# A change to a kernel

A Trainium2 kernel in Tile. Each change is traced through the code before it is run; then its result is given, and at the end why.

## The inputs

From the reference program:

~~~python
kernel_name = 'mk_cond_seq_d1_seqx_r2_4bd396'
~~~

The reference program's inputs, by name, type and shape:

~~~text
x: float32 [8, 1024, 512]
cond_1024: float32 [8, 512]
L0_cond_Wqkv: float32 [512, 1536]
L0_cond_Wproj: float32 [512, 512]
L0_cond_bproj: float32 [512]
L0_cond_W1: float32 [512, 2048]
L0_cond_b1: float32 [2048]
L0_cond_W2: float32 [2048, 512]
L0_cond_b2: float32 [512]
L0_cond_g1: float32 [512]
L0_cond_be1: float32 [512]
L0_cond_g2: float32 [512]
L0_cond_be2: float32 [512]
L0_cond_Wada: float32 [512, 3072]
L0_cond_bada: float32 [3072]
~~~

## The kernel

This version passes the check below. Parts that the changes do not touch are left out, as marked.

~~~python
from contextlib import ExitStack
import concourse.bass as bass
import concourse.tile as tile
from concourse import mybir
from concourse.bass import ts
from concourse.masks import make_causal_mask, make_identity
from concourse._compat import with_exitstack
F32 = mybir.dt.float32
BF16 = mybir.dt.bfloat16
AF = mybir.ActivationFunctionType
ALU = mybir.AluOpType
AX = mybir.AxisListType
# ... lines 13 to 36 left out
):
    nc = tc.nc
    B, T, D = x.shape
    HD = W1.shape[1]
    P = 128
    hd = D // H
    scale = float(hd) ** -0.5
    TB = 512
    NTT = TB // P
    NHALF = T // TB
    NC = D // P
# ... lines 48 to 50 left out
    NQ = HD // D
    HB = D // 2
    RING = 9
    const = ctx.enter_context(tc.tile_pool(name="const", bufs=1))
    wp = ctx.enter_context(tc.tile_pool(name="wp", bufs=RING))
    kvp = ctx.enter_context(tc.tile_pool(name="kvp", bufs=3))
    act = ctx.enter_context(tc.tile_pool(name="act", bufs=2))
    xrp = ctx.enter_context(tc.tile_pool(name="xrp", bufs=1))
    pp = ctx.enter_context(tc.tile_pool(name="pp", bufs=1))
    rowp = ctx.enter_context(tc.tile_pool(name="rowp", bufs=1))
    tmp = ctx.enter_context(tc.tile_pool(name="tmp", bufs=2))
    small = ctx.enter_context(tc.tile_pool(name="small", bufs=2))
    kept = ctx.enter_context(tc.tile_pool(name="kept", bufs=1, space=bass.MemoryType.DRAM))
    ps_st = ctx.enter_context(tc.tile_pool(name="ps_st", bufs=1, space=PSUM))
    ps_po = ctx.enter_context(tc.tile_pool(name="ps_po", bufs=1, space=PSUM))
    ps_l = ctx.enter_context(tc.tile_pool(name="ps_l", bufs=1, space=PSUM))
    ctx.enter_context(tc.manual_schedule())
    blocks = [(b, h) for b in range(B) for h in range(NHALF)]
    NB = len(blocks)
    now = {"PE": 0.0, "DVE": 0.0, "ACT": 0.0, "POOL": 0.0}
    written, left = {}, {}
    shape = [None]
    pool_spans = []
    NEVER = float("inf")
    SYNC, PIPE, SWITCH, TABLE = 100, 250, 150, 1283
# ... lines 76 to 81 stand in the diff
            t = max(t, written.get(k, 0.0))
        for k in writes:
            t = max(t, left.get(k, 0.0))
        return t
    def note(engine, ns, reads=(), writes=(), port=False):
        start = max(now[engine], due(reads, writes))
# ... lines 88 to 93 stand in the diff
            del pool_spans[:-16]
        for k in reads:
            left[k] = max(left.get(k, 0.0), end + SYNC)
        for k in writes:
            written[k] = end + SYNC
        return end
    def note_pe(ns, form, reads=(), writes=()):
        now["PE"] = max(now["PE"], due(reads, writes))
        if shape[0] != form:
            shape[0] = form
            now["PE"] += SWITCH
        note("PE", ns, reads)
        spent[0] += ns
        for k in writes:
            written[k] = now["PE"] + PIPE
    def note_act(ns, func, reads=(), writes=()):
        if func is not None and table[0] != func:
            table[0] = func
            ns += TABLE
        note("ACT", ns, reads, writes)
    def exp_table():
        if table[0] != "exp":
            nc.scalar.preload_act_table_set("natural_log_exp_and_others")
    def sooner(reads, writes, dve, act):
        t = due(reads, writes)
        return "DVE" if max(now["DVE"], t) + dve <= max(now["ACT"], t) + act else "ACT"
    margin = [1500]
    def either(out, a, b, op, reads, writes):
# ... lines 122 to 125 left out
        t = due(reads, writes)
        if max(now["DVE"], t) + on_dve + margin[0] < max(now["POOL"], t) + on_pool:
# ... lines 128 to 135 left out
    def bank_at():
        free = [left.get(("l", i), 0.0) for i in range(3) if not live[i]]
        return min(free, default=NEVER)
    def lin_bank():
        i = min(
            (i for i in range(3) if not live[i]),
            key=lambda i: left.get(("l", i), 0.0),
# ... lines 143 to 145 left out
    def copy_out(dst, bank, src, writes=(), last=True):
        key = ("l", bank)
        if sooner([key], writes, 690, 585) == "DVE":
            nc.vector.tensor_copy(dst, src)
            note("DVE", 690, [key], writes)
        else:
            nc.scalar.copy(dst, src)
            note_act(585, None, [key], writes)
        live[bank] = not last
    def combine_out(out, bank, src, other, reads=(), writes=(), op=ALU.add, last=True):
# ... lines 156 to 161 left out
            nc.tensor.matmul(
                ps[r, :], lhsT[:, r], rhs, start=start, stop=stop, skip_group_check=True
            )
        n = 1
        for d in rhs.shape[1:]:
            n *= d
        note_pe(2 * COLUMN * n, "columns", reads, [] if bank is None else [("l", bank)])
    MM = 853
    TR = 108
    def rows_of(w, i, k):
        r0 = (i * NC + k) * P
        return w[r0 : r0 + P, :]
    def quarter(w, i, kh, fh):
        r0, f0 = kh * HB, i * D + fh * HB
        if w is W2:
            r0, f0 = kh * (HD // 2) + i * HB, fh * HB
        return w[r0 : r0 + HB, f0 : f0 + HB].rearrange("(k p) n -> p k n", p=P)
    def mlp_steps(n):
        return [("u", n, i) for i in range(NQ)] + [("d", n, part) for part in range(4)]
    plan = {
        -1: [("mod", 1), ("turn",), ("mod", 0), ("sums", "k", 0), ("at", 0)]
        + [("load_xa", 1), ("sums", "q", 0), ("k", 0), ("norm_a", 1), ("q", 0), ("columns",)]
        + [("sums", "v", 0), ("at", 1), ("v", 0)],
# ... lines 185 to 217 stand in the diff
    def source_of(step):
        kind = step[0]
        if kind == "u":
            return W1, step[-1]
        if kind == "proj":
            return Wproj, 0
        return column_source[kind]
    ORDER = ("A11", "A12", "S2", "S1", "S3", "S4", "A22")
    DOWN_ORDER = (("A11", "S1"), ("S4", "A12"), ("S2",), ("S3", "A22"))
    AT = {"A11": (0, 0), "A12": (1, 0), "A22": (1, 1)}
    FULL = {"A11": (0, 0), "A12": (1, 0), "A21": (0, 1), "A22": (1, 1)}
    RAW = ((0, 0), (1, 0), (0, 1), (1, 1))
    GATES = {"a": (2, bproj), "m": (5, None)}
    def raw_step(step):
        return step[0] in ("k", "q", "v") and step[1] == 0
    def pieces_of(step):
        kind = step[0]
        if kind == "mod" and step[1] < 2:
            return []
        if kind == "mod":
            return [(Wada, step[1], kh, fh) for kh, fh in RAW]
        if kind == "gates":
            return [(Wada, GATES[step[1]][0], kh, fh) for kh, fh in RAW]
        if kind == "beside":
            return pieces_of(step[1])
        if kind == "proj" and step[1] not in plain_proj:
            return [(Wproj, 0, *AT[a]) if a in AT else (Wproj, 0, a) for a in ORDER]
        if kind == "proj":
# ... lines 246 to 260 left out
    order = [at for w in range(-1, NB + 1) for step in plan[w] for at in pieces_of(step)]
    costs = {"at": 16 * TR, "mt": 16 * TR, "gates": 4 * MM, "mod": 4 * MM}
    costs["at"] = 0
    costs.update({kind: 14 * MM for kind in ("k", "q", "v", "u", "proj")})
    def planned_time(w):
        parts = sum(8 * MM * len(DOWN_ORDER[step[2]]) for step in plan[w] if step[0] == "d")
        return parts + sum(costs.get(step[0], 0) for step in plan[w])
    ring, used, taken = [], set(), [0]
    queue_free = [0.0]
    def fetch(upto=NEVER):
        while len(ring) < min(len(order), upto) and (len(ring) < RING or len(ring) - RING in used):
# ... lines 272 to 276 left out
            w = wp.tile([P, D], F32, tag="w", name=f"w_{i}")
            if len(at) == 4:
                nc.sync.dma_start(w.rearrange("p (k n) -> p k n", n=HB), quarter(*at))
            elif is_sum:
# ... lines 281 to 284 left out
            queue_free[0] = max(queue_free[0], now["PE"]) + 450
# ... lines 286 to 303 left out
    def row_tile(name):
        return tmp.tile([P, NTT, D], F32, tag="hat", name=name, bufs=1)
    def load_x(n):
        b, h = blocks[n]
# ... lines 308 to 321 left out
    for i in (1, 0):
        ada[i] = act.tile([P, NC, TB], F32, tag="hT", name=f"ada_{i}", bufs=NQ)
        for kh in range(2):
            nc.sync.dma_start(
                ada[i][:, 2 * kh : 2 * kh + 2, :],
                Wada[kh * HB : (kh + 1) * HB, i * D : (i + 1) * D].rearrange("(k p) n -> p k n", p=P),
            )
    cond_act = tmp.tile([P, TB], F32, tag="top", name="cond_act", bufs=1)[:B, :]
# ... lines 330 to 334 left out
    for some in row_sets:
        count = sum(n for _, n in some)
        rows = tmp.tile([P, TB], F32, tag="y", name=f"rows_{first_row}")[:count, :P]
        r0 = 0
        for v, n in some:
            engine = nc.sync if row_tiles else nc.scalar
            engine.dma_start(rows[r0 : r0 + n, :], v.rearrange("(c p) -> c p", p=P))
# ... lines 342 to 377 left out
    def modulation(i):
        at = [] if i in ada else take(4)
# ... lines 380 to 398 left out
        flat = small.tile([P, P], F32, tag="flat", name=f"flat_{i}", bufs=1)
# ... lines 400 to 407 left out
        if i in NORMS:
# ... lines 409 to 413 left out
            nc.vector.scalar_tensor_tensor(gain, grown, 1.0, spread(o_g), ALU.add, ALU.mult)
            nc.vector.scalar_tensor_tensor(shift, grown, 1.0, spread(o_b), ALU.add, ALU.mult)
            nc.vector.tensor_tensor(shift, shift, spread(O_BADA + shift_at * NC), ALU.add)
# ... lines 417 to 427 left out
    def gates(kind):
        i, bias = GATES[kind]
        at = take(4)
        part = {kf: halves(j) for kf, j in zip(RAW, at)}
        b_gate = tmp.tile([P, D], F32, tag="y", name=f"b_gate_{kind}")[:B, :]
        nc.sync.dma_start(b_gate, bada[i * D : (i + 1) * D].unsqueeze(0).to_broadcast([B, D]))
        if bias is not None:
            b_out = tmp.tile([P, D], F32, tag="y", name=f"b_out_{kind}")[:B, :]
            nc.sync.dma_start(b_out, bias.unsqueeze(0).to_broadcast([B, D]))
# ... lines 437 to 455 left out
        for name, row in made:
            kept_rows[name] = kept.tile([B, D], F32, tag=f"kept_{name}", name=f"kept_{name}")
            nc.sync.dma_start(kept_rows[name], row)
    def gate_broadcasts(b, kind):
        for name in [name for name in (f"g{kind}", f"gb{kind}") if name in kept_rows]:
            row = rowp.tile([P, D], F32, tag=f"row{name}", name=f"row_{name}_{b}")
            nc.sync.dma_start(row, kept_rows[name][b : b + 1, :].to_broadcast([P, D]))
# ... lines 463 to 465 left out
        at = sum(1 for other in jobs if other[2]) if first else len(jobs)
        jobs.insert(at, (job, reads, first))
    def run_jobs(everything=False):
        while jobs and (
            everything or (now["DVE"] <= now["PE"] and due(jobs[0][1]) <= now["PE"])
# ... lines 471 to 473 left out
    def run_transfers(everything=False):
        while transfers and (
            everything or max(queue_free[0], transfers[0][0]) <= now["PE"]
        ):
            ready, transfer = transfers.pop(0)
            queue_free[0] = max(queue_free[0], now["PE"], ready) + 700
            transfer()
    pool_jobs = []
    def run_pool_jobs(everything=False):
        while pool_jobs and (
            everything or (now["POOL"] <= now["PE"] and due(pool_jobs[0][1]) <= now["PE"])
# ... lines 485 to 493 left out
    def run_excursions(limit=None):
        n = len(excursions) if limit is None else min(limit, len(excursions))
        for _ in range(n):
            excursions.pop(0)[0]()
    def hurry():
        while jobs and due(jobs[0][1]) <= now["PE"] + 500:
            jobs.pop(0)[0]()
        while excursions and due(excursions[0][1]) <= now["PE"] + 500:
            excursions.pop(0)[0]()
    hats, last_rows = {}, []
    def normalize(tiles, key, sources):
        for t in range(NTT):
            written["hat", key, t] = NEVER
# ... lines 507 to 510 left out
        def statistics(t):
            st = small.tile([P, nc.vector.BN_STATS_DIM], F32, tag="st", name=f"st_{key}_{t}")
# ... lines 513 to 525 left out
        def apply():
            rows = row_tile(f"xh_{key}") if key[0] == "m" else None
            for t, xt in enumerate(tiles):
                xh = xt if rows is None else rows[:, t, :]
                if key == "a0" and t % 2:
                    nc.vector.tensor_scalar(
                        xh, xt, rstd[:, t : t + 1], offset[:, t : t + 1], ALU.mult, ALU.add
# ... lines 533 to 543 left out
    def normalize_tile(xt, key, t, source):
        mv = small.tile([P, 2], F32, tag="mv1", name=f"mv_{key}_{t}")
        rstd = small.tile([P, 1], F32, tag="rstd1", name=f"rstd_{key}_{t}")
        offset = small.tile([P, 1], F32, tag="offset1", name=f"offset_{key}_{t}")
        st = small.tile([P, nc.vector.BN_STATS_DIM], F32, tag="st", name=f"st_{key}_{t}")
# ... lines 549 to 555 left out
        written["hat", key, t] = NEVER
# ... lines 557 to 575 left out
    def turn_rows(key, tiles, xm):
        squares = xm.rearrange("p c (j r) -> p (c j) r", r=P)
        there = kept.tile([D, TB], F32, tag=f"turned_{int(key[1:]) % 2}", name=f"turned_{key}")
        def turn(t):
# ... lines 580 to 583 left out
            if t == NTT - 1:
                ready = now["DVE"] + SYNC
                for a in range(P // SQ):
                    transfers.append((ready, lambda a=a: put(a)))
                transfers.append((ready + 5000, get))
# ... lines 589 to 593 left out
        def get():
            nc.sync.dma_start(xm, there.rearrange("(c p) n -> p c n", p=P))
            written["spread", key] = queue_free[0] + 5000
        written["spread", key] = NEVER
        for t in range(NTT):
            add_job(lambda t=t: turn(t), [("hat", key, t)])
    def modulated(key, gain, shift, b, guards):
        for t in ("B11", "B21", "B22", "T1", "T2", "T3", "T4"):
            written[key, t] = NEVER
# ... lines 603 to 619 left out
        at = {t: (key, t) for t in part}
# ... lines 621 to 624 left out
        for c in range(NC):
# ... lines 626 to 629 left out
            elif turned is None:
# ... lines 631 to 644 left out
            if on_dve:
                nc.vector.tensor_scalar(
                    xm[:, c, :], from_ps, gain[:, c, b : b + 1], shift[:, c, b : b + 1],
                    ALU.mult, ALU.add,
# ... lines 649 to 652 left out
                    xm[:, c, :], from_ps, AF.Identity,
                    bias=shift[:, c, b : b + 1], scale=gain[:, c, b : b + 1],
                )
                note_act(780, None, [held], writes)
            if turned is None and not rows_turned:
                live[bank] = False
            if c == 1:
                nc.vector.tensor_tensor(part["T1"], part["T1"], part["B11"], ALU.subtract)
                note("DVE", 700, [at["B11"], at["T1"]], [at["T1"]], port=True)
        nc.vector.tensor_tensor(part["T2"], part["B22"], part["T1"], ALU.subtract)
        note("DVE", 700, [at["B22"], at["T1"]], [at["T2"]], port=True)
        for out, a, b in (("T3", "T2", "B11"), ("T4", "B21", "T2")):
            if turned is None:
                either(part[out], part[a], part[b], ALU.subtract, [at[a], at[b]], [at[out]])
            else:
                nc.vector.tensor_tensor(part[out], part[a], part[b], ALU.subtract)
                note("DVE", 700, [at[a], at[b]], [at[out]], port=True)
    def accumulate(pairs, reads=(), close=True):
        yield reads, [BANK]
        bank = lin_bank()
        for i, (lhsT, rhs) in enumerate(pairs):
            if i:
                yield [], []
            matmul(banks[bank], lhsT, rhs, i == 0, close and i == len(pairs) - 1, reads, bank)
        return bank
    qTs, kTs, vs = {}, {}, {}
    projected, valued = set(), set()
    xm_of, hTs, hidden = {}, {}, set()
    SUMS = (("S1", "A21", "A22", ALU.add), ("S2", "S1", "A11", ALU.subtract),
            ("S3", "A11", "A21", ALU.subtract), ("S4", "A12", "S2", ALU.subtract))
    LABEL = {id(Wqkv): "qkv", id(W1): "up", id(W2): "down", id(Wproj): "proj"}
    def keep(w, i, a, piece):
        at = kept.tile([P, D], F32, tag=f"kept_{LABEL[id(w)]}_{i}_{a}", name=f"kept_{LABEL[id(w)]}_{i}_{a}")
        kept_sums[id(w), i, a] = at
        nc.sync.dma_start(at, piece)
    def weight_sums(step, part):
        w, i = source_of(step)
        stage = act.tile([P, NC, TB], F32, tag="hT", name=f"sums_{step[0]}_{i}", bufs=NQ)
        got = {"A11": part[0, 0], "A12": part[1, 0], "A21": part[0, 1], "A22": part[1, 1]}
        for j, (out, a, b, op) in enumerate(SUMS):
            got[out] = stage[:, j, :].rearrange("p (k n) -> p k n", n=HB)
            nc.gpsimd.tensor_tensor(got[out], got[a], got[b], op)
            keys = [("sums", *step, x) for x in (a, b)]
            note("POOL", 1290, keys, [("sums", *step, out)])
            keep(w, i, out, stage[:, j, :])
        return got
    IN_PLACE = (("A22", "A21", "A22", ALU.add, "S1"), ("A21", "A11", "A21", ALU.subtract, "S3"),
                ("A11", "A22", "A11", ALU.subtract, "S2"), ("A12", "A12", "A11", ALU.subtract, "S4"))
    def preparation():
        todo = [(Wproj, 0)] + [(w, i) for w in (W1, W2) for i in range(NQ)]
        loaded = []
        def load(w, i):
            stage = act.tile([P, NC, TB], F32, tag="hT", name=f"prep_{LABEL[id(w)]}_{i}", bufs=NQ)
# ... lines 706 to 710 left out
            loaded.append((w, i, got, now["PE"] + 12000))
        load(*todo.pop(0))
        while loaded:
# ... lines 714 to 716 left out
            if (w is W2, i) == (True, 0):
                written["prepared up"] = 0.0
# ... lines 719 to 724 left out
    def run_preparation(everything=False):
        while prepared[0] is not None:
            if not everything and (
                now["PE"] < prepared[0][1] or min(now["POOL"], now["DVE"]) > now["PE"]
# ... lines 729 to 732 left out
            except StopIteration:
                prepared[0] = None
                written["prepared"] = 0.0
    summed = {}
    def sum_weights(step):
        at = take(4)
        part = {kf: halves(j) for kf, j in zip(RAW, at)}
        w = weight_sums(step, part)
        w.update({a: part[kf] for a, kf in AT.items()})
        summed[step] = at, w
    tail_key = [None]
    def strassen(step, x, dest, target, row, done, put=None, after={}):
        name = "_".join(map(str, step))
# ... lines 746 to 753 left out
        def product(a, t, bank=None):
            start = bank is None
            reads = [(x, t)] + ([("sums", *step, a)] if raw and a[0] == "S" else [])
            for i in range(2):
                for k in range(2):
                    if i + k:
                        yield [], []
                    elif start:
# ... lines 762 to 780 left out
        def place(f, t, bank, other=None, reads=(), last=True):
            if put is not None:
                put(f, t, bank, blocks_of(bank), other, reads, last)
            elif other is None:
# ... lines 785 to 787 left out
        def partial(kind):
            return tmp.tile([P, 2, HB], F32, tag=kind, name=f"{kind}_{name}", bufs=1)
        k1, k2, k4 = "p1", "u2", "u4"
        a = yield from product("A11", "B11")
        p1 = partial("p1")
        copy_out(p1, a, blocks_of(a), [k1], last=False)
        before = tail_key[0]
        early = written.get(before, 0.0) == NEVER
        if early:
            a = yield from product("A12", "B21", a)
            place(0, 0, a)
        b = yield from product("S2", "T2")
        if written.get(before, 0.0) == NEVER:
            yield [before], []
        u2 = partial("u2")
        combine_out(u2, b, blocks_of(b), p1, [k1], [k2])
        if not early:
            a = yield from product("A12", "B21", a)
            place(0, 0, a)
        c = yield from product("S1", "T1")
        u4 = partial("u4")
        combine_out(u4, c, blocks_of(c), u2, [k2], [k4], last=False)
        d = yield from product("S3", "T3")
        place(1, 1, d, u4, [k4], last=False)
        key = ("tail", *step)
        def tail():
            yield from product("S4", "B22", c)
            place(0, 1, c, u2, [k2])
            yield from product("A22", "T4", d)
            place(1, 0, d, u2, [k2])
            if raw:
                release(*at)
            written[key] = 0.0
            done()
# ... lines 822 to 830 stand in the diff
            f"a{n}",
            lambda f, t: dst[:, half(f, 2), half(t, HB)],
            (tag, n),
            False,
            done,
        )
    def project_v(step):
        n = step[1]
        yield [("free for v", n)], []
        def valued_now():
            valued.add(n)
            written["v done", n] = 0.0
        v = kvp.tile([P, NTT, D], F32, tag="v", name=f"v_{n}", bufs=2)
        vs[n] = v
        yield from strassen(
            step,
            f"a{n}",
            lambda f, t: v[:, half(t, 2), half(f, HB)],
            ("v", n),
            True,
            valued_now,
        )
    residual, stored = {}, {}
    y_count, y_keys = [0], {}
# ... lines 855 to 859 left out
    LANDING = 10000
    def add_to(xt, other, reads, writes, op=ALU.add):
        either(xt, xt, other, op, [*reads, *writes], writes)
    def half_sums(n, t):
# ... lines 864 to 867 left out
        if t == "T1":
# ... lines 869 to 873 left out
            for other in ("B11", "B21", "B22"):
                written[key, other] = 0.0
            for other in ("T2", "T3", "T4"):
                written[key, other] = NEVER
        part = xm_of[key]
        if t == "T2":
            part[t] = tmp.tile([P, 2, HB], F32, tag="t2", name=f"t2_{n}", bufs=1)
# ... lines 881 to 884 left out
    def project_half(n):
        yield [("attended", n)], []
        half_sums(n, "T2")
        for other in ("B11", "B21", "B22"):
            written[f"p{n}", other] = written["att", n]
        for t in range(NTT):
            xt_job = lambda t=t: add_to(
                residual[n][:, t, :], gate_rows["gba"], [("row", "gba")], [("xr", n, t)]
            )
            pool_jobs.append((xt_job, [("xr", n, t)]))
        def put(f, t, bank, ps, other, reads, last):
            c = half(f, HB)
            y = tmp.tile([P, 2, HB], F32, tag="y", name=f"y_{n}_{f}_{t}", bufs=2)
            ky = y_key("proj", True)
# ... lines 899 to 904 left out
            add_to(residual[n][:, half(t, 2), c], y, [ky], [("xr", n, 2 * t), ("xr", n, 2 * t + 1)])
        def done():
            run_pool_jobs(True)
            normalize([residual[n][:, t, :] for t in range(NTT)], f"m{n}", [("xr", n, t) for t in range(NTT)])
            written["normal", n] = 0.0
        after = {"B11": lambda: half_sums(n, "T3"), "B21": lambda: half_sums(n, "T4")}
        yield from strassen(("proj", n), f"p{n}", None, None, True, done, put, after)
    def project_out(n):
        at = take(NC)
# ... lines 914 to 916 left out
        for t, xt in enumerate(tiles):
            xt_job = lambda t=t, xt=xt: add_to(xt, gate_rows["gba"], [("row", "gba")], [("xr", n, t)])
            pool_jobs.append((xt_job, [("xr", n, t)]))
        last = n == NB - 1
        begun = []
        def begin(t):
            bank = yield from accumulate(
# ... lines 924 to 926 left out
        for t, xt in enumerate(tiles):
            if last:
                while len(begun) <= max(t, 1):
                    yield from begin(len(begun))
# ... lines 931 to 936 left out
            else:
                bank = yield from accumulate(
                    [(attT[:, c, ts(t, P)], piece(at[c])) for c in range(NC)], [("att", n)]
                )
            y = tmp.tile([P, D], F32, tag="y", name=f"y_{n}_{t}", bufs=2)
            ky = y_key("proj", True)
            combine_out(y, bank, banks[bank], gate_rows["ga"], [("row", "ga")], [ky], ALU.mult)
            if last:
                run_pool_jobs(True)
                nc.vector.tensor_tensor(xt, xt, y, ALU.add)
                note("DVE", 700, [ky, ("xr", n, t)], [("xr", n, t)], port=True)
                following = normalize_tile(xt, f"m{n}", t, ("xr", n, t))
# ... lines 949 to 951 left out
            else:
                add_to(xt, y, [ky], [("xr", n, t)])
# ... lines 954 to 957 left out
        if not last:
            normalize(tiles, f"m{n}", [("xr", n, t) for t in range(NTT)])
    def up(step):
        _, n, q = step
# ... lines 962 to 969 left out
        def finished():
            if q == NQ - 1:
                written["m used", n] = 0.0
# ... lines 973 to 975 left out
        written["g", n, q] = NEVER
        hT = act.tile([P, NC, TB], F32, tag="hT", name=f"hT_{n}_{q}", bufs=NQ)
        hTs[n, q] = hT
        yield from strassen(
# ... lines 980 to 987 left out
    def settle(n, f, t, y, ky):
        c = half(f, HB)
        gate = gate_rows["gm"][:, c].unsqueeze(1).to_broadcast([P, 2, HB])
        keys = [("xr", n, 2 * t), ("xr", n, 2 * t + 1)]
        add_to(y, gate, [("row", "gm")], [ky], ALU.mult)
        add_to(residual[n][:, half(t, 2), c], y, [ky], keys)
    def store(n, t):
        b, h = blocks[n]
# ... lines 996 to 998 left out
        stored[n + 1] = max(stored.get(n + 1, 0.0), due([("xr", n, 2 * t), ("xr", n, 2 * t + 1)]))
    def down(n, part):
        left_half, right_half = slice(0, HB), slice(HB, TB)
        at = iter(take(NQ * len(DOWN_ORDER[part])))
# ... lines 1003 to 1006 left out
        def combine(engine, out, a, b):
            for q in range(2):
                views = [hTs[n, 2 * places[o][0] + q][:, :, places[o][1]] for o in (out, a, b)]
                if engine is nc.vector:
                    engine.tensor_tensor(*views, ALU.subtract)
# ... lines 1012 to 1035 left out
        def last_product(u3, next_pieces):
# ... lines 1037 to 1039 left out
            xr = residual[n]
            b, h = blocks[n]
            for m in range(2):
                nc.vector.tensor_tensor(u3[:, m, :], u3[:, m, :], gate, ALU.mult)
                nc.vector.tensor_tensor(xr[:, m, c], xr[:, m, c], u3[:, m, :], ALU.add)
                note("DVE", 800, [key("u3")], [("xr", n, m)])
            for m in range(2):
# ... lines 1047 to 1060 left out
                nc.vector.tensor_tensor(xr[:, m, c], xr[:, m, c], y, ALU.add)
                note("DVE", 800, [("l", bank)], [("xr", n, m)])
                live[bank] = False
                r0 = h * TB + m * P
                nc.sync.dma_start(out[b, r0 : r0 + P, :], xr[:, m, :])
            release(*next_pieces)
        def stage(kind, tag, bufs=1):
            return tmp.tile([P, 2, HB], F32, tag=tag, name=f"{kind}_d_{n}", bufs=bufs)
        def key(kind):
            return {"u1": "p1", "u3": "p1", "u5": "u4", "u2": "u2"}.get(kind) or y_key(kind)
        got = partials
        if part == 0:
            yield [("g", n, 0), ("g", n, 1), "prepared"], []
            combine(nc.vector, "B12", "B12", "B11")
            bank, ps = yield from product("B11")
# ... lines 1076 to 1078 left out
            bank, ps = yield from product("B12")
            got["u5"] = stage("p5", "u4")
            copy_out(got["u5"], bank, ps, [key("u5")])
        elif part == 1:
            bank, ps = yield from product("B22")
# ... lines 1084 to 1088 left out
            bank, ps = yield from product("B21")
# ... lines 1090 to 1094 left out
        elif part == 2:
            bank, ps = yield from product("B22")
# ... lines 1097 to 1102 left out
        else:
            u2, u5 = got["u2"], got["u5"]
            bank, ps = yield from product("B11")
# ... lines 1106 to 1110 left out
            if n == NB - 1:
                yield from last_product(u3, next_pieces=[next(at) for _ in range(NQ)])
                return
            bank, ps = yield from product("B21")
            y = stage("y21", "y", 2)
            y_key("y21", True)
            combine_out(y, bank, ps, u3, [key("u3")], [key("y21")])
            settle(n, 1, 0, y, key("y21"))
            store(n, 0)
            for q in range(NQ):
                hTs.pop((n, q))
    def perform(step):
        kind = step[0]
        if kind == "mod":
            yield from modulation(step[1])
        elif kind == "columns":
            parameter_columns()
        elif kind == "turn":
            yield from turn_first()
        elif kind == "gates":
            yield from gates(step[1])
        elif kind == "load_xa":
            x_pre[step[1]] = load_x(step[1])
            written["x", f"a{step[1]}"] = now["PE"] + 6000
# ... lines 1135 to 1149 stand in the diff
            normalize(x_pre.pop(step[1]), key, [("x", key)] * NTT)
        elif kind == "at":
            n = step[1]
            guards = [("m used", n - 3)] if n > 2 else [("v done", 0)] if n == 2 else []
            start(modulated(f"a{n}", *columns_of["a"], blocks[n][0], guards))
        elif kind == "beside":
            start(perform(step[1]))
        elif kind == "sums":
            sum_weights(step[1:])
        elif kind == "mt":
            n = step[1]
            guards = [("v done", n + 1)]
            start(modulated(f"m{n}", *columns_of["m"], blocks[n][0], guards))
        elif kind == "k":
            yield [("free for k", step[1])], []
            yield from project_T(step, kTs, kvp, "kT", lambda: None)
        elif kind == "q":
            yield from project_T(step, qTs, act, "qT", lambda: projected.add(step[1]))
        elif kind == "v":
            yield from project_v(step)
        elif kind == "preps":
            prepared[0] = [preparation(), 0.0]
            written["prepared up"] = written["prepared"] = NEVER
        elif kind == "rows":
            gate_broadcasts(*step[1:])
        elif kind == "proj":
            n = step[1]
            written["hat", f"m{n}", 0] = NEVER
            yield from (project_out if n in plain_proj else project_half)(n)
        elif kind == "u":
            yield from up(step)
        elif kind == "d":
            yield from down(*step[1:])
# ... lines 1183 to 1188 stand in the diff
    def advance(thread):
        try:
            thread[1] = next(thread[0])
        except StopIteration:
            thread[0] = None
            if thread is not main:
                sides.remove(thread)
    def start(it):
        thread = [it, None]
        sides.append(thread)
        advance(thread)
    def wait_of(need):
        reads, writes = need
        t = due(reads, [k for k in writes if k is not BANK])
        if BANK in writes:
            t = max(t, bank_at())
        return max(0.0, t - now["PE"])
    def threads():
        return sides + ([main] if main[0] is not None else [])
    def linear_wait():
        return min((wait_of(thread[1]) for thread in threads()), default=NEVER)
    def work():
        if linear_wait() == NEVER:
# ... lines 1212 to 1214 left out
        if linear_wait() == NEVER:
            run_preparation(True)
        assert linear_wait() < NEVER
        before = spent[0]
        advance(min(threads(), key=lambda thread: wait_of(thread[1])))
        done_linear[0] += spent[0] - before
# ... lines 1221 to 1227 left out
    done_linear = [0.0]
    def open_main(windows, rate):
        main[0] = linear(windows)
        stream["due"] = done_linear[0] = 0.0
        stream["rate"] = rate
        advance(main)
    def until(condition):
        while not condition():
            work()
    def step_aside(reads, writes):
        while threads():
            if linear_wait() == NEVER:
                hurry()
            own, other = wait_of((reads, writes)), linear_wait()
            if done_linear[0] < stream["due"]:
                if other > own + 100:
                    break
            elif own <= max(other, 50):
                break
            work()
        while BANK in writes and bank_at() == NEVER:
# ... lines 1249 to 1254 left out
    groups = [(n, g) for n in range(NB) for g in range(NC)]
    def score_units(n, g):
        h = blocks[n][1]
# ... lines 1258 to 1270 left out
    def weight_units(n, g):
        h = blocks[n][1]
# ... lines 1273 to 1284 left out
    units = [u for ng in groups for u in score_units(*ng)]
# ... lines 1286 to 1289 left out
    unit_at = [0]
# ... lines 1291 to 1293 left out
    def keys_of(n, kh):
        return kTs[n - blocks[n][1] + kh]
# ... lines 1296 to 1300 left out
    def scores(n, g, parts):
        h = blocks[n][1]
        for gg in {part[4]: None for part in parts}:
            if (n, gg) not in maxima:
                maxima[n, gg] = small.tile([P, 2, NTT, HPG], F32, tag="mx", name=f"mx_{n}_{gg}")
        reads = [("qT", n), ("kT", n - h + parts[0][1])]
# ... lines 1307 to 1314 left out
        if units[unit_at[0] + 1 :] == [] or units[unit_at[0] + 1][:2] != (n, g):
            split_maxima(n, g, h)
    def scores_by_heads(n, g, parts, reads):
        h = blocks[n][1]
        for some in (range(HPG - 1), range(HPG - 1, HPG)):
            step_aside(reads, [BANK])
            of = {j: lin_bank() for j in some}
            for qt, kh, c0, w, gg in parts:
                for j, bank in of.items():
# ... lines 1324 to 1333 left out
            for j, bank in of.items():
                if parts[0][1] == h:
# ... lines 1336 to 1340 left out
                    nc.vector.tensor_tensor(place, place, shape_of, ALU.add)
# ... lines 1342 to 1348 left out
    def scores_at_once(n, g, parts, reads):
        h = blocks[n][1]
        step_aside(reads, ["st"])
        sc = ps_st.tile([P, HPG, TB], F32, tag="st", name=f"sc_{n}_{g}_{parts[0][0]}_{parts[0][1]}")
# ... lines 1353 to 1364 left out
        if parts[0][1] == h:
# ... lines 1366 to 1369 left out
            nc.vector.tensor_tensor(place, place, shape_of.to_broadcast(place.shape), ALU.add)
# ... lines 1371 to 1376 left out
    def split_maxima(n, g, h):
# ... lines 1378 to 1381 left out
        rest = small.tile([P, NTT, HPG], F32, tag="rest", name=f"rest_{n}_{g}")
# ... lines 1383 to 1385 left out
        ready = due([("mx", n, g)])
        on_pool = max(now["POOL"], ready) + 1000 < max(now["DVE"], ready) + 2200
        engine = nc.gpsimd if on_pool else nc.vector
        engine.tensor_copy(high, m)
        engine.tensor_tensor(rest, m, high, ALU.subtract)
        engine.tensor_copy(middle, rest)
        engine.tensor_tensor(low, rest, middle, ALU.subtract)
        for _ in range(4):
# ... lines 1394 to 1398 left out
    def maxima_rows():
        while rows_due:
# ... lines 1401 to 1411 left out
            row = tmp.tile([P, TB], BF16, tag="mrow", name=f"mrow_{n}_{g}")
# ... lines 1413 to 1419 left out
    def weights_T(n, g, parts):
        h = blocks[n][1]
        qT = qTs[n]
        reads = [("qT", n), ("kT", n)] + [("mrow", n, gg) for gg in {part[3] for part in parts}]
        step_aside(reads, ["st"])
        st = ps_st.tile([P, HPG, TB], F32, tag="st", name=f"st_{n}_{g}_{parts[0][0]}")
# ... lines 1426 to 1437 left out
        for k, c0, w, gg in parts:
            kT = keys_of(n, k // NTT)
            for j in range(HPG):
                r = slice(j * hd, (j + 1) * hd)
                nc.tensor.matmul(
                    st[:, j, c0 : c0 + w],
                    kT[r, gg, ts(k % NTT, P)],
# ... lines 1445 to 1451 left out
        pT = pp.tile([P, HPG, TB], F32, tag=f"p{slot}", name=f"pT_{n}_{g}_{parts[0][0]}")
# ... lines 1453 to 1456 left out
        if parts[0][0] >= h * NTT:
            for _, c0, _, _ in parts:
# ... lines 1459 to 1470 left out
    def weigh(n, g, parts, pT, slot, last):
        h = blocks[n][1]
        reads = [("p", slot), ("v", n - h + parts[-1][0] // NTT)]
        step_aside(reads, ["po"] if parts[0][0] == 0 else [])
        if parts[0][0] == 0:
            outs[n, g] = ps_po.tile([P, TB], F32, tag="o", name=f"po_{n}_{g}")
        po = outs[n, g]
        for k, c0, w, _ in parts:
# ... lines 1479 to 1490 left out
    def finish(n, g):
# ... lines 1492 to 1494 left out
        step_aside([("acc", n, g), *(("p", slot) for *_, slot in more)], [BANK])
        bank = lin_bank()
        terms = [(0, TB, acc, slot)] + [(c0, w, pT, slot) for parts, pT, slot in more for _, c0, w, _ in parts]
# ... lines 1498 to 1505 left out
        free_p.extend([slot, *(held for *_, held in more)])
        top = tmp.tile([P, TB], F32, tag="top", name=f"top_{n}_{g}", bufs=1)
        rec = tmp.tile([P, TB], F32, tag="rec", name=f"rec_{n}_{g}", bufs=1)
# ... lines 1509 to 1526 left out
        if (n, g) == first_end:
# ... lines 1528 to 1530 left out
            written["attended", n] = 0.0
# ... lines 1532 to 1535 left out
        if n == NB - 1 and g == NC - 2:
# ... lines 1537 to 1540 left out
        if g == NC - 1:
            written["attended", n] = 0.0
    shared = {}
    def add_weights(n, g, parts, pT, slot):
# ... lines 1545 to 1548 left out
        for _, c0, w, _ in parts:
            for j in range(HPG):
                into = acc[:, j, TB - w :]
                keys = [("p", slot)], [("acc", n, g), ("p", first)]
                if j % 2 and (n, g) == groups[-1]:
                    nc.vector.tensor_tensor(into, into, pT[:, j, c0 : c0 + w], ALU.add)
                    note("DVE", 150 + 2 * w, *keys, port=True)
                else:
                    nc.gpsimd.tensor_tensor(into, into, pT[:, j, c0 : c0 + w], ALU.add)
                    note("POOL", 230 + 2.07 * w, *keys)
    def attend():
        previous = None
        for n in range(NB):
            h = blocks[n][1]
            slots = []
            mine = sum(exp_need(parts) for g in range(NC) for parts in weight_units(n, g))
            for g in range(NC):
                nxt = groups.index((n, g)) + 1
                n_slots = len(weight_units(n, g))
                over = n_slots - 1 if g % 2 == 0 else n_slots
                for k in range(n_slots):
                    upto = len(units)
                    if nxt < len(groups):
                        lo, m = first_unit[groups[nxt]], len(score_units(*groups[nxt]))
                        upto = lo + min(m, -(-(k + 2) * m // over))
                        if (n, g) == (0, NC - 1) and k < n_slots - 1:
                            upto = lo + k
                        if k == n_slots - 1 and nxt + 1 < len(groups):
# ... lines 1577 to 1591 stand in the diff
                maxima_rows()
                if previous is not None:
                    close(*previous)
                for i in (n, n + 1) if h == 0 else (n,):
                    written["free for v", i] = 0.0
                if k > 0:
                    add_weights(n, g, [part for part in parts if part[3] == g], pT, slot)
                previous = (n, g, parts, pT, slot, k == n_slots - 1)
                if (n, g, k) == (0, NC - 1, n_slots - 1):
                    next_scores()
                    close(*previous)
                    previous = None
                while unit_at[0] < upto:
                    ns = score_need(*units[unit_at[0]])
                    next_scores()
                    if h == 0:
                        run_excursions(1)
                    pace(ns)
                if previous is None:
                    maxima_rows()
        return previous
    def close(n, g, parts, pT, slot, last):
        until(lambda: n - blocks[n][1] + parts[-1][0] // NTT in valued)
        own, other = [[part for part in parts if (part[3] == g) == of] for of in (True, False)]
        weigh(n, g, own, pT, slot, last)
        if other:
            shared[n, g + 1] = other, pT, slot
        elif parts[0][0] > 0 and (n, g) != first_end:
            free_p.append(slot)
        if parts[0][0] == 0:
            totals[n, g] = (pT, slot)
            if (n, g) in shared:
                more, pT, slot = shared.pop((n, g))
                weigh(n, g, more, pT, slot, False)
                add_weights(n, g, more, pT, slot)
                if (n, g) != first_end:
                    free_p.append(slot)
        if last:
            finish(n, g)
    def next_scores():
        until(lambda: units[unit_at[0]][0] in projected)
        scores(*units[unit_at[0]])
        unit_at[0] += 1
    def pace(ns):
        stream["due"] += ns * stream["rate"]
    def exp_need(parts):
        used = parts[-1][1] + parts[-1][2]
        return 600 + 900 * used / TB
    def score_need(n, g, parts):
        ns = 300 + sum(100 + 2100 * w / TB for _, _, _, w, _ in parts)
        return ns + (150 + 550 * len(parts) if parts[0][1] == blocks[n][1] else 0)
# ... lines 1643 to 1648 stand in the diff
        if n > 1:
            written["free for v", n] = NEVER
        if n > 2:
            written["free for k", n] = NEVER
    for t in range(NTT):
        written["att", NB - 1, t] = NEVER
    ident_b = const.tile([P, P], BF16, tag="ident_b", name="ident_b")
    nc.vector.tensor_copy(ident_b, ident)
    normalize(x_pre.pop(0), "a0", [("x", "a0")] * NTT)
    run_jobs(True)
    open_main([-1], 1.0)
    b2_rows = const.tile([P, 2, HB], F32, tag="b2_rows", name="b2_rows")
    nc.scalar.dma_start(b2_rows.rearrange("p a n -> p (a n)"), b2.unsqueeze(0).to_broadcast([P, D]))
    nc.gpsimd.tensor_tensor(b2_rows[:, 1, :], b2_rows[:, 1, :], b2_rows[:, 0, :], ALU.subtract)
    until(lambda: 0 in projected)
    for _ in range(len(TRIANGLE)):
        next_scores()
    maxima_rows()
    next_scores()
    until(lambda: main[0] is None)
    alone[0] = False
    open_main(range(NB + 1), 1.0)
    open_unit = attend()
    alone[0] = True
    margin[0] = 0
    run_excursions()
    run_jobs(True)
    written["attended", NB - 1] = 0.0
# ... lines 1677 to 1682 stand in the diff
    "L0_cond_Wqkv",
    "L0_cond_Wproj",
    "L0_cond_bproj",
    "L0_cond_W1",
    "L0_cond_b1",
    "L0_cond_W2",
    "L0_cond_b2",
    "L0_cond_g1",
    "L0_cond_be1",
    "L0_cond_g2",
    "L0_cond_be2",
    "L0_cond_Wada",
    "L0_cond_bada",
]
_OUTS = [((8, 1024, 512), "float32")]
def kernel(**inputs):
    import numpy as _np
    import concourse.bacc as _bacc
    import concourse.tile as _tile
    from concourse import mybir as _mybir
    from concourse.bass_utils import run_bass_kernel_spmd as _run
    nc = _bacc.Bacc("TRN2", target_bir_lowering=False, num_devices=1)
    arrays, args = {}, []
    for name in _INS:
# ... lines 1707 to 1721 left out
~~~

## The check

Each version is built for the chip and then run in the instruction-level simulator with its race detector on. The run must end, and the outputs must be finite and agree with the reference within bounds. A version can fail by a data race, a semaphore race, a deadlock, NaN or inf, wrong values, a read of memory that it has not written, or a refusal by the build. The simulator fills memory that was never written with NaN and refuses most reads of bytes that still belong to an earlier tile. Tile gives a tile its slot at its first write; tiles of one tag take their slots in the order in which the code first writes them, while other ready work may be reordered; a deadlock over slots is found when the kernel is built.

## Change 1, to the kernel above

~~~diff
--- before.py
+++ after.py
@@ -76,6 +76,7 @@
     COLUMN = 0.84
     table = [None]
     spent = [0.0]
+    busy = {}
     def due(reads=(), writes=()):
         t = 0.0
         for k in reads:
@@ -88,6 +89,7 @@
         if port:
             start = max([start] + [b for a, b in pool_spans if a <= start < b])
         end = start + ns
+        busy[engine] = busy.get(engine, 0) + ns
         now[engine] = end
         if engine == "POOL":
             pool_spans.append((start, end))
@@ -185,33 +187,36 @@
         0: [("load_xa", 2), ("preps",), ("k", 1), ("norm_a", 2), ("gates", "a"), ("q", 1)]
         + [("mod", 4), ("at", 2), ("v", 1), ("mod", 3), ("gates", "m")],
     }
-    late = []
+    late, downs = [], []
     for w in range(1, NB):
         n = w - 1
         m = mlp_steps(n)
         even = blocks[n][1] == 0
         rows_a = [("rows", blocks[n][0], "a")] if even else []
         rows_m = [("rows", blocks[n][0], "m")] if even else []
-        own = m[:1] + ([("load_xa", w + 2)] if w + 2 < NB else []) + m[1:3]
-        own += [("norm_a", w + 2)] if w + 2 < NB else []
+        at = [("at", w + 2)] if w + 2 < NB else []
+        ups = m[:1] + ([("load_xa", w + 2)] if w + 2 < NB else []) + m[1:3]
+        ups += ([("norm_a", w + 2)] if w + 2 < NB else []) + m[3:4] + at
+        head = rows_a + [("load_xr", n)]
+        if w == 1:
+            steps = head + [("k", w + 1), ("proj", n), ("mt", n), ("q", w + 1)]
+        elif w == 2:
+            steps = downs[2:] + [("v", w)] + head + [("proj", n), ("mt", n), ("q", w + 1), ("k", w + 1)]
+        elif w < NB - 1:
+            steps = late + head + [("v", w), ("proj", n), ("mt", n)] + downs + [("q", w + 1), ("k", w + 1)]
+        else:
+            steps = late + head + [("v", w), ("proj", n), ("mt", n)] + downs
+        cut = m[2] if blocks[w][1] == 0 else None
+        i = ups.index(cut) if cut in ups else len(ups)
+        plan[w] = steps + rows_m + ups[:i]
+        late, downs = ups[i:], m[4:]
+        if w == 1:
+            plan[w] += downs[:2]
         if w == NB - 1:
-            steps = late[:1] + [("load_xr", n)] + rows_a + [("proj", n), ("mt", n)] + late[1:]
-            steps += [("v", w)] + rows_m + own + m[3:6]
-            late = m[6:]
-        else:
-            steps = late + [("v", w), ("load_xr", n)] + rows_a + [("proj", n), ("k", w + 1)]
-            if w == 1:
-                steps = [("load_xr", n)] + rows_a + [("k", w + 1), ("proj", n)]
-            steps += [("mt", n), ("q", w + 1)] + rows_m + own
-            at = [("at", w + 2)] if w + 2 < NB else []
-            if blocks[w][1] == 0:
-                late = m[3:4] + at + m[4:]
-            else:
-                steps += m[3:4] + at + m[4:6]
-                late = m[6:]
-        plan[w] = steps
+            plan[w] += late + downs[:2]
+            downs = downs[2:]
     n = NB - 1
-    plan[NB] = [("load_xr", n), late[0], ("beside", ("proj", n)), late[1], ("mt", n)] + mlp_steps(n)
+    plan[NB] = [("load_xr", n), downs[0], ("beside", ("proj", n)), downs[1], ("mt", n)] + mlp_steps(n)
     plain_proj = (NB - 2, NB - 1)
     kept_sums = {}
     column_source = {"k": (Wqkv, 1), "q": (Wqkv, 0), "v": (Wqkv, 2)}
@@ -822,9 +827,14 @@
         written[key] = NEVER
         tail_key[0] = key
         start(tail())
+    def key_tag(n):
+        return "odd_kT" if n % 2 else f"even_kT_{n // 2 % 2}"
     def project_T(step, store, pool, tag, done):
         n = step[1]
-        dst = pool.tile([P, NC, TB], F32, tag=tag, name=f"{tag}_{n}")
+        if tag == "kT":
+            dst = pool.tile([P, NC, TB], F32, tag=key_tag(n), name=f"{tag}_{n}", bufs=1)
+        else:
+            dst = pool.tile([P, NC, TB], F32, tag=tag, name=f"{tag}_{n}")
         store[n] = dst
         yield from strassen(
             step,
@@ -1135,15 +1145,17 @@
         elif kind == "load_xr":
             n = step[1]
             b, h = blocks[n]
-            if n == NB - 2:
-                xr = kvp.tile([P, NTT, D], F32, tag="kT", name=f"xr_{n}")
+            if n % 2:
+                yield [("free for xr", n)], []
+                spare = key_tag(min(n + 3, NB))
+                xr = kvp.tile([P, NTT, D], F32, tag=spare, name=f"xr_{n}", bufs=1)
             else:
                 xr = xrp.tile([P, NTT, D], F32, tag="xr", name=f"xr_{n}")
             residual[n] = xr
             for t in range(NTT):
                 r0 = h * TB + t * P
                 nc.sync.dma_start(xr[:, t, :], x[b, r0 : r0 + P, :])
-                landed = max(now["PE"], stored.get(n, 0.0)) + LANDING + 700 * t
+                landed = max(now["PE"], stored.get(n - 1, 0.0)) + LANDING + 700 * t
                 written["xr", n, t] = landed
         elif kind == "norm_a":
             key = f"a{step[1]}"
@@ -1183,6 +1195,7 @@
     def linear(windows):
         for w in windows:
             for step in plan[w]:
+                print("STEP", round(now["PE"]/1e3), step)
                 yield from perform(step)
     main, sides = [None, None], []
     stream = {"due": 0.0, "rate": 0.0}
@@ -1577,15 +1590,18 @@
                             upto += max(1, len(score_units(*groups[nxt + 1])) // n_slots)
                     slots.append((g, k, n_slots, upto))
             mine += sum(score_need(*unit) for unit in units[unit_at[0] : slots[-1][3]])
+            print("STEP", round(now["PE"]/1e3), "=== window", n, round(done_linear[0]/1e3), round(stream["due"]/1e3))
             stream["rate"] = planned_time(n) / mine * (0.7 if n == 0 else 1.0)
             written["free for k", n + 2 if n % 2 else n + 1] = 0.0
             written["free for k", n + 1] = 0.0
+            written["free for xr", n - 1] = 0.0
             for g, k, n_slots, upto in slots:
                 if (n, g) == groups[-1]:
                     margin[0] = -2000
                 parts = weight_units(n, g)[k]
                 while rows_due and any((n, part[3]) not in m_rows for part in parts):
                     maxima_rows()
+                if k == 0: print("STEP", round(now["PE"]/1e3), "      weights", n, g)
                 pT, slot = weights_T(n, g, parts)
                 run_excursions(1)
                 pace(exp_need(parts))
@@ -1643,6 +1659,7 @@
     needs = sum(exp_need(parts) for n in range(NB) for g in range(NC) for parts in weight_units(n, g))
     needs += sum(score_need(*unit) for unit in units)
     for n in range(NB):
+        written["free for xr", n] = 0.0 if n == NB - 1 else NEVER
         written["attended", n] = NEVER
         written["v done", n] = NEVER
         written["m used", n] = NEVER
@@ -1677,6 +1694,7 @@
     close(*open_unit)
     run_jobs(True)
     drain()
+    print("MODEL", now, {k: round(v) for k, v in busy.items()})
 _INS = [
     "x",
     "cond_1024",
~~~

### Trace

1. The diff, hunk by hunk.
   - `busy` sums modelled time in `note`.
   - The plan loop reorders steps per window. `late` holds unfinished ups and `downs` holds the down parts.
   - `key_tag` splits the three "kT" slots of `kvp` into `odd_kT`, `even_kT_0` and `even_kT_1`, each with `bufs=1`.
   - `load_xr` puts odd residuals into an even key tag, gated by `("free for xr", n)`. Even residuals take `xrp`.
   - `landed` reads `stored` at `n - 1`.
   - Prints are added, the new gate is opened in `attend` and initialised, and a final print is added.

2. Constants: the output is (8, 1024, 512), so NB = 16, NC = 4 and NTT = 4. A key tile holds 4*512*4 = 8 KiB per partition. Three slots before and three tags of one slot after are both 24 KiB, so space closes.

3. Even tags. kT_0, kT_4, kT_8 and kT_12 take `even_kT_0`; kT_2, kT_6, kT_10 and kT_14 take `even_kT_1`. For xr_1, `min(4, 16)` gives `even_kT_0`. xr_3 gets `even_kT_1`, xr_13 gets `even_kT_0` (16//2%2 = 0), and xr_15 is clamped to 16, so also `even_kT_0`. Is kT_14 hit by xr_15? No: it sits in `even_kT_1`.

4. Could xr_1 be written before the last reader of kT_0? kT_0 serves windows 0 and 1. The gate `written["free for xr", n - 1] = 0.0` opens xr_1 at the start of window 2, after every `weights_T` of block 1. The carried `previous` only reads pT and v. Closed by that line.

5. Could kT_4 take its slot before xr_1 is finished? plan[3] is late, head, v 3, proj 2, mt 2, the downs of n = 1, then q 4, k 4. Down part 3 ends with `store(n, 0)` before main reaches k 4. For xr_15, plan[15] holds the downs of 13, so xr_13 is finished before plan[16]. xr_2 in `xrp` follows xr_0, whose last downs open plan[2]. These orders close.

6. Odd tag: kT_3 replaces kT_1. `written["free for k", n + 2 if n % 2 else n + 1]` opens k 3 already at the start of window 1, while kT_1 is still read. Can k 3 run there? In plan[2], ("v", 2) stands before it and waits on ("free for v", 2), which opens in window 2 after the carried close. In plan[4], v 4 protects k 5 likewise. Closed.

7. Does main block where attention needs it? In window 2, `free for xr` 1 is already open, and `attended` 1 follows the carried close. mt 1 needs v done 2, and v 2 precedes it. No circular wait is visible. The `stored` index only moves a modelled time.

8. The plan also swaps projections. Before, every listed window put ("k", w+1) before ("q", w+1). Now w = 2 onward ends with `("q", w + 1), ("k", w + 1)`. Who tells the scores that keys exist? `next_scores` has only `until(lambda: units[unit_at[0]][0] in projected)`, and `projected` is filled by q alone; k passes `lambda: None`.

9. Was the old order safe by itself? In `strassen`, before u2: `if written.get(before, 0.0) == NEVER: yield [before], []`. A later projection therefore waits for the earlier tail, so with k first, q's done implied that k's tail was done. With q first, q's done implies nothing about k.

10. Does timing hide it? Take window 4. plan[4], by the costs in units of MM: v 5's predecessor v 4 is 14, proj 3 is 14, downs of n = 2 are 7*8 = 56, q 5 is 14, k 5 is 14, u0 and u1 are 28. The total is about 140 with nothing late (w = 3 has `cut = None`). q 5 ends near 98/140 = 70 percent and k 5 near 80 percent.

11. When are block 5 scores first asked for? At g = 2, last slot, `upto += max(1, ...)` reaches into (5, 0), and g = 3 covers the rest. The causal first-half blocks cost about 3.8 us of weights and 9 us of scores per group by `exp_need` and `score_need`; a group of block 5 scores costs about 19 us. Block 5 is first asked for near 58 percent of `mine`. That is an estimate, since the unit splits are left out.

12. So `until` pushes the linear stream only until q 5's tail ends, then returns. The linear stream is then ahead of `stream["due"]`, so `step_aside` prefers attention. Units with kh = 0 read kT_4, which exists. Units with kh = 1 read kT_5 at roughly 73 percent, before k 5 ends.

13. Does `step_aside(reads, ...)` stop them? reads include ("kT", n-h+kh), and `due` uses `written.get(k, 0.0)`. The printed initialisation sets no NEVER for "kT". Lines 746-753 and 785-787, which could set something, are left out. A single key per target is passed, `(tag, n)`. If each `place` notes it as written, the first placement (0, 0) already gives it a finite time while blocks (0, 1) and (1, 0) wait for the tail. The printed lines contain no guard for a whole kT.

14. What follows in the machine? A score matmul issued before the remaining placements reads kT_5 bytes not yet written as kT_5. They still belong to kT_3 in `odd_kT`. Under the manual schedule the later write becomes a write after that read, so no wait supplies the data. If k 5 had not begun, `keys_of` would miss its key and the build would stop; by step 12 it has probably begun.

15. Odd windows: in window 3, k 4 ends near 72 percent, and block 4's scores are wanted later because block 3's groups are heavy. There the order may hold by timing alone. The even windows carry the fault.

16. Prints and `busy` touch no device memory.

17. Weighing: slot reuse and gates close in steps 3 to 7. The swap of q and k leaves `projected` without its former meaning. On the estimated pacing, the scores of an odd block reach its keys before they are fully placed. The forecast is a read of key bytes that still hold another tile's data, with doubt left by the hidden strassen lines and the pacing estimate.

Verdict before the run: it reads memory that it has not written, or goes out of bounds (chance of passing: 40 in 100).

### Result

The version read memory that it had not written, or went out of bounds.

~~~text
RuntimeError: Attempt to read data for sbuf tensor kT_4_8140 (id: 639) accessed memory that's potentially conflicting with
  - xr_1_4862 (line 1151, id: 394)
~~~

## Trying a fix

Steps 8, 9 and 13 found this fault: scores wait for q alone. It strikes first at kT_4, whose unplaced bytes still belong to xr_1 in even_kT_0, not at the forecast kT_5. Scores must also wait for the key tail; a guard there keeps the new order.

~~~diff
--- before.py
+++ after.py
@@ -683,4 +683,5 @@
     qTs, kTs, vs = {}, {}, {}
     projected, valued = set(), set()
+    keys_done = set()
     xm_of, hTs, hidden = {}, {}, set()
     SUMS = (("S1", "A21", "A22", ALU.add), ("S2", "S1", "A11", ALU.subtract),
@@ -1175,5 +1176,5 @@
         elif kind == "k":
             yield [("free for k", step[1])], []
-            yield from project_T(step, kTs, kvp, "kT", lambda: None)
+            yield from project_T(step, kTs, kvp, "kT", lambda: keys_done.add(step[1]))
         elif kind == "q":
             yield from project_T(step, qTs, act, "qT", lambda: projected.add(step[1]))
@@ -1646,5 +1647,7 @@
             finish(n, g)
     def next_scores():
-        until(lambda: units[unit_at[0]][0] in projected)
+        n, _, parts = units[unit_at[0]]
+        first = n - blocks[n][1]
+        until(lambda: n in projected and all(first + part[1] in keys_done for part in parts))
         scores(*units[unit_at[0]])
         unit_at[0] += 1
~~~

The key projection now reports from its tail, after its last placement, and each score unit waits for every key block it names. Units on earlier keys may still start after q. The gate for k n + 1 is open in window n, and k 4 follows the downs that finish xr_1, so no circular wait appears. No tile is added. Longer waits inside next_scores shift the emitted order, so a hidden pacing or slot fault remains possible. Chance of passing: 79 in 100.

The patched version passed the check.

The run confirms the guard in the simulator; the patched version was not run on a chip. The patch cures the fault: a score unit is issued only once each key block it names has been fully placed. It keeps the new plan order and gives up only those scores that ran ahead of their own keys. Whether waiting per unit, rather than for the whole block, gains anything was not tested.

## Why change 1 failed

The rule: a consumer must be emitted after every write that it reads, and where a flag is the only guard, the flag must be set after all those writes. `until(lambda: units[unit_at[0]][0] in projected)` asks for q alone.

Before the change k came first, and `yield [before], []` held q back, before its `u2`, until the earlier tail had ended, so q's `done()` implied finished keys.

In the failing version the slot was shared through `key_tag(min(n + 3, NB))`, which for n = 1 is `key_tag(4)`. In plan[3], k 4 had begun and its unplaced quadrants still held the residual. The message names only the tiles; the patch, which changes only when score units are issued, points to a score matmul as the reader.

On a chip (not run), too, the later placement is ordered after the read, so nothing supplies the keys and scores would use residual rows.

The trace in hindsight. The forecast was right, and the cause too. Steps 8 and 9 decided it.

Step 15 names the wrong place: "there the order may hold by timing alone. The even windows carry the fault." The reported tile is projected in plan[3], and window 3 is odd. Steps 12 and 14 followed `kT_5` over `kT_3`, a later case that the message does not reach.

Step 8's "`w = 2` onward ends with" is too wide: for w = 15 there is no q or k.

Steps 10 to 12 rested on estimated pacing, step 13 on left-out lines. The failing run settles that no hidden guard held the read back; the patched version passed with one added.

To carry over. When a plan reorders two producers and consumers wait on a flag set by only one of them, check what made that flag imply the other was complete, and test every window rather than the one the estimated pacing favours.
